# A change to a kernel

A Trainium2 kernel in Tile for eight cores. Each change is traced through the code before it is run; then its result is given, and at the end why.

## The inputs

From the reference program:

~~~python
kernel_name = 'mk_vit_tower_d1_tok_img1024_r4_df9e49'
~~~

The reference program's inputs, by name, type and shape, before any split over the cores:

~~~text
x: bfloat16 [64, 3, 224, 224]
L0_tok_W: bfloat16 [256, 768]
L0_tok_b: bfloat16 [256]
L0_attn_log_A: bfloat16 [256]
L0_attn_W_B: bfloat16 [256, 256]
L0_attn_b_B: bfloat16 [256]
L0_attn_W_C: bfloat16 [256, 256]
L0_attn_b_C: bfloat16 [256]
L0_attn_W_D: bfloat16 [256, 256]
L0_attn_b_D: bfloat16 [256]
L0_attn_log_dt: bfloat16 [1]
L0_ffn_in_proj_w: bfloat16 [768, 256]
L0_ffn_in_proj_b: bfloat16 [768]
L0_ffn_out_proj_w: bfloat16 [256, 256]
L0_ffn_out_proj_b: bfloat16 [256]
L0_ffn_ln1_g: bfloat16 [256]
L0_ffn_ln1_b: bfloat16 [256]
L0_ffn_ln2_g: bfloat16 [256]
L0_ffn_ln2_b: bfloat16 [256]
L0_ffn_wg: bfloat16 [256, 8]
L0_ffn_w1: bfloat16 [8, 256, 1024]
L0_ffn_b1: bfloat16 [8, 1024]
L0_ffn_w2: bfloat16 [8, 1024, 256]
L0_ffn_b2: bfloat16 [8, 256]
~~~

## The kernel

This version passes the check below. Parts that the changes do not touch are left out, as marked.

~~~python
import numpy as np
import concourse.bass as bass
import concourse.tile as tile
from concourse import mybir
from concourse.libnrt import ArmIdentity, PhysicalAddress, get_dma_mask_from_physical
from concourse.kernels.custom_comms.mesh import (
    tile_mesh_allgather_device,
    tile_mesh_alltoall_device,
)
F32, F16, BF = mybir.dt.float32, mybir.dt.float16, mybir.dt.bfloat16
AF, ALU, AX = mybir.ActivationFunctionType, mybir.AluOpType, mybir.AxisListType
G8 = [list(range(8))]
CAP, NT, NC, NP, NQ = 1568, 196, 26, 13, 208
EPS = 1e-5
GROUPS = [(0, 2), (2, 5), (5, 9), (9, 13)]
FIN = [(0, 2), (2, 5), (5, 7), (7, 9), (9, 11), (11, 13)]
def input_shard_spec():
    ax = ("core_a", "core_b", "hbm")
    return {
        "x": (ax, None, None, None),
        "L0_ffn_w1": (ax, None, None),
        "L0_ffn_b1": (ax, None),
        "L0_ffn_w2": (ax, None, None),
        "L0_ffn_b2": (ax, None),
    }
def _consts():
    k = np.arange(128)[:, None]
    m = np.arange(128)[None, :]
    ident = k == m
# ... lines 30 to 34 left out
    e01 = (k < 2) & (m >= 0)
    f16 = np.concatenate([ident, row, first, tri, dup, blk, e01, e01, e01, e01], 1).astype(np.float16)
    tab = np.zeros((8, 32), np.float32)
    for c in range(8):
        tab[c, 0:13] = [1.0 if 26 * c + 2 * t < NT else 0.0 for t in range(13)]
        tab[c, 16:24] = [1.0 if cc < c else 0.0 for cc in range(8)]
    return f16, tab
def kernel(tc, ins, outs):
    nc = tc.nc
    V, S, P, T, Q = nc.vector, nc.scalar, nc.gpsimd, nc.tensor, nc.sync
    ins = {k: v[:] for k, v in ins.items()}
    out = outs[0][:]
    big_np, tab_np = _consts()
    big_d = nc.inline_tensor(big_np, name="cst_big")
    tab_d = nc.inline_tensor(tab_np, name="cst_tab")
    hsnd = nc.dram_tensor("hsnd", [8, 8, NC, 256], BF)
    hrcv = nc.dram_tensor("hrcv", [8, 8, NC, 256], BF)
    gdr = nc.dram_tensor("gdr", [4, 32, 128], F16)
    pid = nc.sync.partition_id()
    with tc.sbuf_pool(name="const", bufs=1) as cp:
        A = tc.tile_pool(name="pa", bufs=1)
        ap_ = A.__enter__()
        big = cp.tile([128, 1280], F16, name="big")
        Q.dma_start(out=big[:, 0:128], in_=big_d[:, 0:128])
        x = ins["x"]
        xt = [ap_.tile([126, 3584], BF, name=f"X{t}") for t in range(3)]
        def load_x(t):
            n = 3 if t < 2 else 2
            xsrc = x[3 * t:3 * t + n].rearrange("i c (gh pr) w -> (i c gh) (pr w)", pr=16)
            for h in range(2):
                Q.dma_start(out=xt[t][0:n * 42, h * 1792:(h + 1) * 1792], in_=xsrc[:, h * 1792:(h + 1) * 1792])
        def load_rows(name, key, rows, pool=cp):
            t = pool.tile([128, rows // 128, ins[key].shape[-1]], BF, name=name)
            Q.dma_start(out=t[:], in_=ins[key].rearrange("(h p) k -> p h k", p=128))
            return t
        br = cp.tile([128, 4, 256], BF, name="br")
        P.memset(br[:], 0.0)
        def brow(slot, r, key):
            Q.dma_start(out=br[r:r + 1, slot, :], in_=ins[key].unsqueeze(0))
        def col(name, key, n):
            t = cp.tile([128, n // 128], BF, name=name)
            src = ins[key]
            src = src if src.ndim == 1 else src[0]
            Q.dma_start(out=t[:], in_=src.rearrange("(h p) -> p h", p=128))
            return t
        def bcast(name, key, n):
            t = cp.tile([128, n], BF, name=name)
            Q.dma_start(out=t[:], in_=ins[key].unsqueeze(0).partition_broadcast(128))
            return t
        Wsb = load_rows("Wsb", "L0_tok_W", 256, ap_)
        load_x(0)
        brow(0, 0, "L0_tok_b")
        Q.dma_start(out=big[:, 128:1280], in_=big_d[:, 128:1280])
        load_x(1)
        WB = load_rows("WB", "L0_attn_W_B", 256, ap_)
        WD = load_rows("WD", "L0_attn_W_D", 256, ap_)
        WC = load_rows("WC", "L0_attn_W_C", 256, ap_)
        brow(1, 0, "L0_attn_b_B")
        brow(2, 0, "L0_attn_b_C")
        brow(2, 1, "L0_attn_b_D")
        ldt = bcast("ldt", "L0_attn_log_dt", 1)
        lAc = col("lAc", "L0_attn_log_A", 256)
        load_x(2)
        WI = load_rows("WI", "L0_ffn_in_proj_w", 768, ap_)
        WO = load_rows("WO", "L0_ffn_out_proj_w", 256, ap_)
        WG = load_rows("WG", "L0_ffn_wg", 256)
        w1 = ap_.tile([128, 2, 1024], BF, name="w1")
        Q.dma_start(out=w1[:], in_=ins["L0_ffn_w1"][0].rearrange("(h p) k -> p h k", p=128))
        w2 = ap_.tile([128, 8, 256], BF, name="w2")
        Q.dma_start(out=w2[:], in_=ins["L0_ffn_w2"][0].rearrange("(h p) k -> p h k", p=128))
        inb = col("inb", "L0_ffn_in_proj_b", 768)
        g1c = col("g1c", "L0_ffn_ln1_g", 256)
        b1nc = col("b1nc", "L0_ffn_ln1_b", 256)
        brow(3, 0, "L0_ffn_out_proj_b")
        eb1 = col("eb1", "L0_ffn_b1", 1024)
        eb2 = col("eb2", "L0_ffn_b2", 256)
        g1b = bcast("g1b", "L0_ffn_ln1_g", 256)
        b1b = bcast("b1b", "L0_ffn_ln1_b", 256)
        g2b = bcast("g2b", "L0_ffn_ln2_g", 256)
        b2b = bcast("b2b", "L0_ffn_ln2_b", 256)
        tab = cp.tile([128, 32], F32, name="tab")
        Q.dma_start(out=tab[:], in_=tab_d[bass.ds(pid, 1), :].partition_broadcast(128))
        ident = big[:, 0:128]
        mrow = big[:, 128:256]
        mfirst = big[:, 256:384]
        mtri = big[:, 384:512]
        mdup = big[:, 512:640]
        e01 = big[:, 768:1280]
        identb = cp.tile([128, 128], BF, name="identb")
        V.tensor_copy(out=identb[:], in_=ident)
        nidentb = cp.tile([128, 128], BF, name="nidentb")
        V.tensor_scalar(nidentb[:], ident, -1.0, None, op0=ALU.mult)
        mh = cp.tile([128, 4], F32, name="mh")
        V.memset(mh[:], -0.5)
        def ln_scalars(pool, mv, n, w, tag, std=None):
            r = pool.tile([128, 3, 4], F32, tag=tag, name=tag)
            V.tensor_scalar(r[:n, 2, 0:w], mv[:, :, 1], EPS, None, op0=ALU.add)
            P.tensor_tensor(out=r[:n, 0, 0:w], in0=r[:n, 2, 0:w], in1=mh[:n, 0:w], op=ALU.pow)
            V.scalar_tensor_tensor(r[:n, 1, 0:w], mv[:, :, 0], -1.0, r[:n, 0, 0:w], op0=ALU.mult, op1=ALU.mult)
            if std is not None:
                V.tensor_tensor(out=std, in0=r[:n, 2, 0:w], in1=r[:n, 0, 0:w], op=ALU.mult)
            return r
        Vb = cp.tile([128, NC, 2, 128], F16, name="Vb")
        P.memset(Vb[:], 0.0)
        oh = cp.tile([128, 16, 8], F16, name="oh")
        pref = cp.tile([128, 8], F32, name="pref")
# ... lines 141 to 143 left out
        for g in range(4):
            gt = cp.tile([128, 16, 8], F16, name=f"gmp{g}")
            P.memset(gt[:], 0.0)
            gmp.append(gt)
        zr = cp.tile([128, 64, 2, NC], F16, name="zr")
        hh = cp.tile([128, NP, 256], BF, name="hh")
        W12 = cp.tile([128, 8, 514], F16, name="W12")
        WIT = cp.tile([128, 2, 768], BF, name="WIT")
        WOT = cp.tile([128, 2, 256], BF, name="WOT")
        wgs = cp.tile([128, 2, 8], F16, name="wgs")
        wgb = cp.tile([128, 8], F32, name="wgb")
        B12 = cp.tile([128, 4, 256], F16, name="B12")
        OBR = cp.tile([128, 256], F16, name="OBR")
        QT = cp.tile([128, 2, NP * 128], F16, name="QT")
        KT = cp.tile([128, 2, NP * 128], F16, name="KT")
        inb32 = cp.tile([128, 6], F32, name="inb32")
        g1c32 = cp.tile([128, 2], F32, name="g1c32")
        with tc.psum_pool(name="psa", bufs=3) as ps, tc.tile_pool(name="wk", bufs=3) as wp:
            def tp(dt=BF):
                return ps.tile([128, 1024], dt, tag="tp", name="tp")
            def mm():
                return ps.tile([128, 512], F32, tag="mm", name="mm", bufs=5)
            WT = ap_.tile([128, 3, 2, 256], BF, name="WT")
            XT = ap_.tile([128, 2, 4768], BF, name="XT")
            V.memset(XT[:, :, 4704:4768], 0.0)
            for q, js in ((0, (0, 1)), (1, (2,))):
                t = tp()
                for a, j in enumerate(js):
                    for h in range(2):
                        for e in range(2):
                            o = ((a * 2 + h) * 2 + e) * 128
                            T.transpose(t[:, o:o + 128], Wsb[:, e, j * 256 + h * 128:j * 256 + h * 128 + 128], identb[:])
                S.copy(out=WT[:, js[0]:js[-1] + 1].rearrange("p j h e -> p (j h e)"), in_=t[:, 0:len(js) * 512])
            XR = []
            for t in range(3):
                n = 126 if t < 2 else 84
                xr = ap_.tile([126, 2, 14, 128], BF, name=f"XR{t}")
                for h in range(2):
                    V.tensor_copy(out=xr[:n, h].rearrange("p g (r c) -> p g r c", r=8),
                                  in_=xt[t][:n, h * 1792:(h + 1) * 1792].rearrange("p (r g c) -> p g r c", r=8, g=14))
                XR.append(xr)
            def patches(t, h):
                n = 126 if t < 2 else 84
                for b in range(2):
                    pt = tp()
                    for w in range(7):
                        T.transpose(pt[:, w * n:(w + 1) * n], XR[t][:n, h, b * 7 + w, :], identb[:n, :n])
                    dst = XT[:, h, t * 1764:t * 1764 + n * 14].rearrange("p (a g) -> p a g", g=14)[:, :, b * 7:b * 7 + 7]
                    (V.tensor_copy if b and t == 0 else S.copy)(out=dst, in_=pt[:, 0:7 * n].rearrange("p (g a) -> p a g", g=7))
            def transposed(dst, src, ro, scale=None):
                for k in range(2):
                    pt = tp()
                    for r in range(ro):
                        T.transpose(pt[:, r * 128:(r + 1) * 128], src[:, r, k * 128:(k + 1) * 128], identb[:])
                    if scale is not None:
                        V.tensor_scalar(dst[:, k, :], pt[:, :ro * 128], scale, None, op0=ALU.mult)
                    else:
                        S.copy(out=dst[:, k, :], in_=pt[:, :ro * 128])
            WBT = ap_.tile([128, 2, 256], BF, name="WBT")
            WDT = ap_.tile([128, 2, 256], BF, name="WDT")
            WCT = ap_.tile([128, 2, 256], F16, name="WCT")
            coef = ap_.tile([128, 2, 2 * NQ], F32, name="coef")
            dt = cp.tile([128, 1], F32, name="dt")
            Ab = cp.tile([128, 2], F32, name="Ab")
            def ssm_weights():
                S.activation(out=dt[:], in_=ldt[:], func=AF.Exp)
                S.activation(out=Ab[:], in_=lAc[:], func=AF.Exp)
                V.tensor_scalar(Ab[:], Ab[:], dt[:], None, op0=ALU.mult)
                S.activation(out=Ab[:], in_=Ab[:], func=AF.Exp, scale=-1.0)
                P.memset(coef[:], 0.0)
                for h in range(2):
                    for i in range(2):
                        c = coef[:, h, i * NQ + 1:(i + 1) * NQ]
                        V.tensor_scalar(c, c, Ab[:, h:h + 1], None, op0=ALU.add)
                transposed(WBT, WB, 2)
                transposed(WDT, WD, 2)
                transposed(WCT, WC, 2, dt[:])
            u = ap_.tile([104, 8, 2, 256], F16, name="u")
            st1 = ap_.tile([104, 8, 2, 2], F32, name="st1")
            std1 = ap_.tile([104, 8, 2], F32, name="std1")
            dstd = ap_.tile([104, 8, 2, 104], F16, name="dstd")
            uT = ap_.tile([128, 2, 8, NQ], F16, name="uT")
            xs = ap_.tile([128, 2, 8, NQ], F16, name="xs")
            zsend = ap_.tile([128, 8, 8, 2, NC], F16, name="zsend")
            hs = ap_.tile([104, 8, 2, 256], BF, name="hs")
            def stats(dst_mv, src, n):
                b6 = wp.tile([128, 6], F32, tag="b6", name="b6", bufs=4)
                V.bn_stats(out=b6[:n, :], in_=src)
                V.bn_aggr(out=dst_mv, in_=b6[:n, :])
            def embed_a(img):
                m = mm()
                for hf in range(2):
                    o = m[:104, hf * 256:(hf + 1) * 256]
                    T.matmul(o, lhsT=e01[:, 0:104], rhs=br[:, 0, :], start=True, stop=False)
                    for k in range(6):
                        j, h = k % 3, k // 3
                        c0 = img * 588 + hf * 312 + j
                        T.matmul(o, lhsT=XT[:, h, c0:c0 + 310:3], rhs=WT[:, j, h, :], start=False, stop=(k == 5))
                for hf in range(2):
                    o = m[:104, hf * 256:(hf + 1) * 256]
                    stats(st1[:, img, hf, :], o, 104)
                r = ln_scalars(wp, st1[:, img], 104, 2, "ra", std1[:, img, :])
                for hf in range(2):
                    S.activation(out=u[:, img, hf, :], in_=m[:104, hf * 256:(hf + 1) * 256], func=AF.Identity, scale=r[:104, 0, hf:hf + 1], bias=r[:104, 1, hf:hf + 1])
                for hf in range(2):
                    P.tensor_scalar(dstd[:, img, hf, :], ident[:104, :104], std1[:, img, hf:hf + 1], None, op0=ALU.mult)
            def embed_b(img):
                t = tp(F16)
                for k in range(2):
                    for hf in range(2):
                        T.transpose(t[:, k * NQ + hf * 104:k * NQ + hf * 104 + 104], u[:, img, hf, k * 128:(k + 1) * 128], ident[:104, :104])
                V.tensor_copy(out=uT[:, :, img, :], in_=t[:, 0:2 * NQ].rearrange("p (k n) -> p k n", k=2))
            def scan(b):
                for h in range(2):
                    m = mm()
                    T.matmul(m[:, 0:2 * NQ], lhsT=br[:, 1, h * 128:(h + 1) * 128], rhs=e01[:, 0:2 * NQ], start=True, stop=False)
                    for k in range(2):
                        T.matmul(m[:, 0:2 * NQ], lhsT=WBT[:, k, h * 128:(h + 1) * 128], rhs=uT[:, k, 2 * b:2 * b + 2, :].rearrange("p a n -> p (a n)"), start=False, stop=(k == 1))
                    V.tensor_tensor_scan(out=xs[:, h, 2 * b:2 * b + 2, :].rearrange("p a n -> p (a n)"), data0=coef[:, h, :], data1=m[:, 0:2 * NQ], initial=0.0, op0=ALU.mult, op1=ALU.add)
            ZS = {}
            def out_a(img):
                m = mm()
                mv = wp.tile([104, 2, 2], F32, tag="mv", name="mv")
                for hf in range(2):
                    o = m[:104, hf * 256:(hf + 1) * 256]
                    n0 = hf * 104
                    T.matmul(o, lhsT=e01[:, 0:104], rhs=br[:, 2, :], start=True, stop=False)
                    T.matmul(o, lhsT=dstd[:, img, hf, :], rhs=u[:, img, hf, :], start=False, stop=False)
                    for k in range(2):
                        T.matmul(o, lhsT=uT[:, k, img, n0:n0 + 104], rhs=WDT[:, k, :], start=False, stop=False)
                    for k in range(2):
                        T.matmul(o, lhsT=xs[:, k, img, n0:n0 + 104], rhs=WCT[:, k, :], start=False, stop=(k == 1))
                for hf in range(2):
                    stats(mv[:, hf, :], m[:104, hf * 256:(hf + 1) * 256], 104)
                r = ln_scalars(wp, mv[:], 104, 2, "ra")
                zs = wp.tile([104, 2, 256], F16, tag="zs", name="zs")
                for hf in range(2):
                    S.activation(out=zs[:, hf, :], in_=m[:104, hf * 256:(hf + 1) * 256], func=AF.Identity, scale=r[:104, 0, hf:hf + 1], bias=r[:104, 1, hf:hf + 1])
                for hf in range(2):
                    S.activation(out=hs[:, img, hf, :], in_=m[:104, hf * 256:(hf + 1) * 256], func=AF.Identity, bias=st1[:, img, hf, 0:1])
                    Q.dma_start(out=hsnd[4 * hf:4 * hf + 4, img], in_=hs[:, img, hf, :])
                ZS[img] = zs
            def out_b(img):
                zs = ZS[img]
                tt = tp(F16)
                for k in range(2):
                    for hf in range(2):
                        T.transpose(tt[:, k * NQ + hf * 104:k * NQ + hf * 104 + 104], zs[:, hf, k * 128:(k + 1) * 128], ident[:104, :104])
                V.tensor_copy(out=zsend[:, :, img].rearrange("p c k n -> p k c n"), in_=tt[:, 0:2 * NQ].rearrange("p (k c n) -> p k c n", k=2, c=8))
            w12m = cp.tile([128, 514], F16, name="w12m")
            w1T = ap_.tile([128, 8, 256], BF, name="w1T")
            def merged_a():
                for q in range(2):
                    t = tp()
                    for k in range(2):
                        for f in range(4):
                            T.transpose(t[:, f * 256 + k * 128:f * 256 + k * 128 + 128], w1[:, k, (q * 4 + f) * 128:(q * 4 + f + 1) * 128], identb[:])
                    S.copy(out=w1T[:, q * 4:q * 4 + 4, :].rearrange("p f d -> p (f d)"), in_=t[:])
            def merged_b():
                for k in range(2):
                    m = mm()
                    for f in range(8):
                        T.matmul(m[:, 0:256], lhsT=w1T[:, f, k * 128:(k + 1) * 128], rhs=w2[:, f, :], start=(f == 0), stop=(f == 7))
                    V.tensor_scalar(w12m[:, k * 256:(k + 1) * 256], m[:, 0:256], g1c32[:, k:k + 1], None, op0=ALU.mult)
                hb = mm()
                for f in range(8):
                    for k in range(2):
                        T.matmul(hb[:, f:f + 1], lhsT=w1[:, k, f * 128:(f + 1) * 128], rhs=b1nc[:, k:k + 1], start=(k == 0), stop=(k == 1))
                hbT = ap_.tile([128, 8], BF, name="hbT")
                V.tensor_tensor(out=hbT[:], in0=hb[:, 0:8], in1=eb1[:], op=ALU.add)
                for d in range(2):
                    for f in range(8):
                        T.matmul(hb[:, 16 + d:17 + d], lhsT=w2[:, f, d * 128:(d + 1) * 128], rhs=hbT[:, f:f + 1], start=(f == 0), stop=(f == 7))
                V.tensor_tensor(out=w12m[:, 512:514], in0=hb[:, 16:18], in1=eb2[:], op=ALU.add)
            def attention_weights():
                V.tensor_copy(out=inb32[:], in_=inb[:])
                V.tensor_copy(out=g1c32[:], in_=g1c[:])
                m = mm()
                T.matmul(m[:, 0:256], lhsT=e01[:, 0:128], rhs=br[:, 3, :], start=True, stop=False)
                for k in range(2):
                    T.matmul(m[:, 0:256], lhsT=inb[:, 4 + k:5 + k].to_broadcast([128, 128]), rhs=WOT[:, k, :], start=False, stop=(k == 1))
                S.copy(out=OBR[:], in_=m[:, 0:256])
                for k in range(2):
                    V.tensor_scalar(wgs[:, k, :], WG[:, k, :], g1c32[:, k:k + 1], None, op0=ALU.mult)
                m = mm()
                for k in range(2):
                    T.matmul(m[:, 0:8], lhsT=b1nc[:, k:k + 1].to_broadcast([128, 128]), rhs=WG[:, k, :], start=(k == 0), stop=(k == 1))
                V.tensor_copy(out=wgb[:], in_=m[:, 0:8])
            with tc.manual_schedule(engines={mybir.EngineType.PE}):
                patches(0, 0)
                patches(0, 1)
                for n in range(8):
                    embed_a(n)
                    if n == 0:
                        ssm_weights()
                    if n < 2:
                        patches(1, n)
                    elif 3 <= n < 5:
                        patches(2, n - 3)
                    if n >= 1:
                        embed_b(n - 1)
                    if n >= 5:
                        out_b(n - 5)
                    if n >= 3:
                        out_a(n - 3)
                    if n == 5:
                        transposed(WOT, WO, 2)
                    if n >= 2 and n % 2 == 0:
                        scan(n // 2 - 1)
                out_a(5)
                embed_b(7)
                out_b(3)
                scan(3)
                transposed(WIT, WI, 6)
                out_b(4)
                attention_weights()
                out_a(6)
                out_a(7)
                out_b(5)
                merged_a()
                out_b(6)
                out_b(7)
                merged_b()
            tile_mesh_alltoall_device(tc, zr[:].rearrange("p (r l) k n -> p r (l k n)", r=8), zsend[:].rearrange("p c l k n -> p c (l k n)"), replica_groups=G8)
            tile_mesh_allgather_device(tc, W12[:], w12m[:], "R p f -> S p R f", replica_groups=G8)
            hin, hout = hsnd[:].rearrange("s l n d -> s (l n d)"), hrcv[:].rearrange("s l n d -> s (l n d)")
            tile_mesh_alltoall_device(tc, hout, hin, "R S F -> S R F", replica_groups=G8)
            for n2 in range(2):
                Q.dma_start(out=hh[n2 * 64:n2 * 64 + 64], in_=hrcv[:].rearrange("r l (t two) d -> two (r l) t d", two=2)[n2])
        A.__exit__(None, None, None)
        with tc.tile_pool(name="pc", bufs=1) as cc, tc.tile_pool(name="wc", bufs=2) as wc, tc.psum_pool(name="psc", bufs=2) as ps:
            def tp16():
                return ps.tile([128, 1024], F16, tag="tp", name="tp16")
            def mm():
                return ps.tile([128, 512], F32, tag="mm", name="mm", bufs=4)
            z1T = cc.tile([128, NP, 2, 128], F16, name="z1T")
            y1 = cc.tile([128, NP, 256], F16, name="y1")
            moe = cc.tile([128, NP, 256], F16, name="moe")
            b12t = cc.tile([128, 2, 4, 128], F16, name="b12t")
            P.memset(b12t[:], 0.0)
            def bias_columns():
                for d in range(2):
                    for t in range(4):
                        P.tensor_copy(out=b12t[:, d, t, t * 8:t * 8 + 8], in_=W12[:, :, 512 + d])
            def bias_rows():
                bt = tp16()
                for t in range(4):
                    for d in range(2):
                        T.transpose(bt[:, t * 256 + d * 128:t * 256 + d * 128 + 128], b12t[:, d, t, :], ident)
                S.copy(out=B12[:].rearrange("p t d -> p (t d)"), in_=bt[:])
            def inputs(g):
                a, b = GROUPS[g]
                np_ = b - a
                W = np_ * 128
                cols = slice(a * 128, b * 128)
                zv = zr[:].rearrange("p l k n -> p k n l")
                for dst, f0, eng in ((QT, 0, 0), (KT, 2, 1)):
                    for f in range(2):
                        m = mm()
                        for k in range(2):
                            T.matmul(m[:, 0:W], lhsT=WIT[:, k, (f0 + f) * 128:(f0 + f + 1) * 128], rhs=zv[:, k, 2 * a:2 * b], start=(k == 0), stop=(k == 1))
# ... lines 405 to 416 left out
            def scores(g):
                a, b = GROUPS[g]
                np_ = b - a
                W = np_ * 128
                sc = ps.tile([128, 2, 512], F32, tag="sc", name="sc", bufs=1)
# ... lines 422 to 428 left out
                mx = wc.tile([128, 2, 8], F32, tag="mx", name="mx")
                sv = sc[:, :, 0:W].rearrange("p h (a m) -> p h a m", m=64)
                V.tensor_reduce(out=mx[:, :, 0:2 * np_], in_=sv, axis=AX.X, op=ALU.max)
                sub = wc.tile([128, 2, 512], F32, tag="sub", name="sub", bufs=1)
                V.tensor_tensor(out=sub[:, :, 0:W].rearrange("p h (a m) -> p h a m", m=64), in0=sv, in1=mx[:, :, 0:2 * np_].unsqueeze(3).to_broadcast([128, 2, 2 * np_, 64]), op=ALU.subtract)
                ex = wc.tile([128, 8, 2, 64], F16, tag="ex", name="ex")
                S.activation(out=ex[:, 0:2 * np_].rearrange("p a h m -> p h a m"), in_=sub[:, :, 0:W].rearrange("p h (a m) -> p h a m", m=64), func=AF.Exp, scale=0.125)
                return ex
            def normalise(g, ex):
                np_ = GROUPS[g][1] - GROUPS[g][0]
                sm = wc.tile([128, 8, 2], F32, tag="sm", name="sm")
                V.tensor_reduce(out=sm[:, 0:2 * np_], in_=ex[:, 0:2 * np_], axis=AX.X, op=ALU.add)
                rs = wc.tile([128, 8, 2], F16, tag="rs", name="rs")
                with nc.allow_low_precision(reason="the weights it scales are float16"):
                    V.reciprocal(out=rs[:, 0:2 * np_], in_=sm[:, 0:2 * np_])
                V.tensor_tensor(out=ex[:, 0:2 * np_], in0=ex[:, 0:2 * np_], in1=rs[:, 0:2 * np_].unsqueeze(3).to_broadcast([128, 2 * np_, 2, 64]), op=ALU.mult)
            def values(g, ex):
                a, b = GROUPS[g]
                np_ = b - a
                W = np_ * 128
# ... lines 449 to 451 left out
                PT = wc.tile([128, 4, 2, 128], F16, tag="PT", name="PT")
                S.copy(out=PT[:, 0:np_].rearrange("p t a l -> p (t a l)"), in_=pt[:, 0:np_ * 256])
                OT = wc.tile([128, 2, 512], F16, tag="OT", name="OT")
# ... lines 455 to 461 left out
            def project_a(g, OT):
# ... lines 463 to 465 left out
                for t0 in range(0, np_, 2):
                    tn = min(2, np_ - t0)
                    ao = mm()
                    mv = wc.tile([128, 2, 2], F32, tag="mv", name="mvc", bufs=3)
# ... lines 470 to 477 left out
                    for t in range(t0, t0 + tn):
                        b6 = wc.tile([128, 6], F32, tag="b6", name="b6c", bufs=4)
                        V.bn_stats(out=b6[:], in_=ao[:, (t - t0) * 256:(t - t0) * 256 + 256])
                        V.bn_aggr(out=mv[:, t - t0, :], in_=b6[:])
                    r = wc.tile([128, 3, 4], F32, tag="rc", name="rc", bufs=3)
# ... lines 483 to 486 left out
            def project_c(g, parts):
                zs1 = []
                for t0, tn, ao, mv, r in parts:
                    V.scalar_tensor_tensor(r[:, 1, 0:tn], mv[:, 0:tn, 0], -1.0, r[:, 0, 0:tn], op0=ALU.mult, op1=ALU.mult)
                    for t in range(t0, t0 + tn):
                        z1 = wc.tile([128, 256], F16, tag="z1", name="z1", bufs=8)
                        S.activation(out=z1[:], in_=ao[:, (t - t0) * 256:(t - t0) * 256 + 256], func=AF.Identity, scale=r[:, 0, t - t0:t - t0 + 1], bias=r[:, 1, t - t0:t - t0 + 1])
                        zs1.append(z1)
                return zs1
            def project_b(g, zs1):
                a, b = GROUPS[g]
                np_ = b - a
                for t0 in range(0, np_, 2):
                    tn = min(2, np_ - t0)
                    pz = tp16()
                    for t in range(t0, t0 + tn):
                        for k in range(2):
                            T.transpose(pz[:, (t - t0) * 256 + k * 128:(t - t0) * 256 + k * 128 + 128], zs1[t][:, k * 128:(k + 1) * 128], ident)
                    V.tensor_copy(out=z1T[:, a + t0:a + t0 + tn].rearrange("p t k n -> p (t k n)"), in_=pz[:, 0:tn * 256])
            def residual(g, zs1, which=None):
                a, b = GROUPS[g]
                for t in which or range(b - a):
                    P.tensor_tensor(out=y1[:, a + t, :], in0=zs1[t][:], in1=g1b[:], op=ALU.mult)
                    P.tensor_tensor(out=y1[:, a + t, :], in0=y1[:, a + t, :], in1=b1b[:], op=ALU.add)
            def gating(g):
# ... lines 512 to 517 left out
                lgs = wc.tile([128, 4, 8], F32, tag="lgs", name="lgs")[:, 0:np_]
                V.tensor_tensor(out=lgs, in0=m[:, 0:np_ * 8].rearrange("p (t e) -> p t e", e=8), in1=wgb[:].unsqueeze(1).to_broadcast([128, np_, 8]), op=ALU.add)
                gm = wc.tile([128, 4], F32, tag="gm", name="gm")[:, 0:np_]
# ... lines 521 to 523 left out
                eq = wc.tile([128, 4, 8], F32, tag="eq", name="eq")[:, 0:np_]
                V.scalar_tensor_tensor(eq, lgs, 0.0, pref[:].unsqueeze(1).to_broadcast([128, np_, 8]), op0=ALU.is_ge, op1=ALU.mult)
                S.activation(out=lgs, in_=lgs, func=AF.Exp)
                gate = wc.tile([128, 4], F32, tag="gate", name="gate")[:, 0:np_]
# ... lines 528 to 533 left out
            def spread(g):
                np_ = GROUPS[g][1] - GROUPS[g][0]
                gt = tp16()
                T.transpose(gt[:, 0:128], gmp[g][:].rearrange("p t e -> p (t e)"), ident)
                gT = wc.tile([128, 128], F16, tag="gT", name="gT")
                S.copy(out=gT[:], in_=gt[:, 0:128])
                Q.dma_start(out=gdr[g, 0:np_ * 8], in_=gT[0:np_ * 8, :])
                gb = wc.tile([128, 4, 8, 128], F16, tag="gb", name="gb")
                Q.dma_start(out=gb[:, 0:np_].rearrange("p t e n -> p (t e n)"), in_=gdr[g:g + 1, 0:np_ * 8].rearrange("o a n -> o (a n)").partition_broadcast(128))
                return gT, gb
            def dispatch(g, t, eng):
                gb = G[g][1]
                a = GROUPS[g][0]
                xg = wc.tile([128, 8, 2, 128], F16, tag="xg", name="xg", bufs=4)
                eng.tensor_tensor(out=xg[:].rearrange("p e k n -> p k e n"), in0=z1T[:, a + t].unsqueeze(2).to_broadcast([128, 2, 8, 128]),
                                  in1=gb[:, t].unsqueeze(1).to_broadcast([128, 2, 8, 128]), op=ALU.mult)
                X[g, t] = xg
# ... lines 551 to 565 left out
            call = cc.tile([128, 8, 8], F16, name="call")
            def counts():
                m = mm()
                for t in range(NP):
                    T.matmul(m[:, 0:8], lhsT=mrow, rhs=oh[:, t, :], start=(t == 0), stop=(t == NP - 1))
                S.activation(out=warm[:], in_=gmp[3][:, 0, 0:1], func=AF.Sqrt)
                cnt = cc.tile([128, 8], F16, name="cnt")
                V.tensor_copy(out=cnt[:], in_=m[:, 0:8])
                tile_mesh_allgather_device(tc, call[:], cnt[:], "R p f -> S p R f", replica_groups=G8)
            def keeps():
# ... lines 576 to 580 left out
                ccm = cc.tile([128, 8, 8], F16, name="ccm")
# ... lines 582 to 586 left out
                kq = cc.tile([128, NP, 8], F32, name="kq")
                V.scalar_tensor_tensor(kq[:], lv, float(CAP), oh[:, 0:NP], op0=ALU.is_lt, op1=ALU.mult)
                kp = cc.tile([128, NP], F32, name="kp")
                V.tensor_reduce(out=kp[:], in_=kq[:], axis=AX.X, op=ALU.add)
                return kp
            every = cc.tile([128, 8, NP, 256], BF, name="every")
            ob = cc.tile([128, NP, 256], BF, name="ob")
            epst = cc.tile([128, 1], F32, name="epst")
            warm = cc.tile([128, 1], F32, name="warm")
# ... lines 596 to 601 left out
            def clear(g):
                a, b = GROUPS[g]
                for c in range(0, 8, 2):
                    P.memset(every[:, c:c + 2, a:b, :].bitcast(F32), 0.0)
            def skip(g):
                a, b = GROUPS[g]
                P.tensor_tensor(out=hh[:, a:b, :], in0=hh[:, a:b, :], in1=b2b[:].unsqueeze(1).to_broadcast([128, b - a, 256]), op=ALU.add)
            def mask(a, b):
                for t in range(a, b):
                    if t in late:
                        S.activation(out=moe[:, t, :], in_=moe[:, t, :], func=AF.Identity, scale=KP[0][:, t:t + 1])
            def final_a(a, b):
                np_ = b - a
                mv = wc.tile([128, 4, 2], F32, tag="mvd", name="mvd", bufs=3)
                v = wc.tile([128, 3, 256], F16, tag="v", name="v", bufs=3)
                for t in range(a, b):
                    V.tensor_tensor(out=v[:, t - a, :], in0=moe[:, t, :], in1=y1[:, t, :], op=ALU.add)
                return a, b, v, mv
            def final_t(a, b, v, mv):
                np_ = b - a
                b6 = wc.tile([128, 4, 6], F32, tag="b6d", name="b6d")
                for t in range(np_):
                    V.bn_stats(out=b6[:, t, :], in_=v[:, t, :])
                for t in range(np_):
                    V.bn_aggr(out=mv[:, t, :], in_=b6[:, t, :])
            def final_q(a, b, v, mv):
                np_ = b - a
                r = wc.tile([128, 4], F32, tag="rd", name="rd", bufs=3)
                S.activation(out=r[:, 0:np_], in_=mv[:, 0:np_, 1], func=AF.Sqrt, bias=epst[:])
                return a, b, v, mv, r
            def final_b(a, b, v, mv, r):
                np_ = b - a
                V.reciprocal(out=r[:, 0:np_], in_=r[:, 0:np_])
                y = wc.tile([128, 3, 256], BF, tag="y", name="y")
                for t in range(np_):
                    V.tensor_scalar(y[:, t, :], v[:, t, :], mv[:, t, 0:1], r[:, t:t + 1], op0=ALU.subtract, op1=ALU.mult)
                V.tensor_tensor(out=y[:, 0:np_], in0=y[:, 0:np_], in1=g2b[:].unsqueeze(1).to_broadcast([128, np_, 256]), op=ALU.mult)
                V.tensor_tensor(out=ob[:, a:b, :], in0=y[:, 0:np_], in1=hh[:, a:b, :], op=ALU.add)
            def send(gather, q, a, b):
                for arm in tc.SwitchCoreId([mybir.EngineType.Pool]):
                    rank = arm.logical % 8
                    dst = phys_of[arm.node_id_4, arm.logical - rank]
                    pa = PhysicalAddress.from_phys(dst, node_id=arm.node_id_4)
                    mask = get_dma_mask_from_physical(int(arm) % 128, dst)
                    gather.remote_dma(every[:, rank, a:b, :], ob[:, a:b, :], remote_sem=gather.sems[q], pid=pa.pnc, routing_id=pa.rid, dma_engine_mask=mask)
                    if rank == 0:
                        total = 0
                        for r in range(8):
                            total += get_dma_mask_from_physical(phys_of[arm.node_id_4, arm.logical + r], dst).bit_count()
                        gather.wait_inc(gather.sems[q], total, acquire=[every[:, :, a:b, :]])
            def store(a, b):
                for t in range(a, b):
                    C = 8 if t < 7 else 7
                    for n2 in range(2):
                        Q.dma_start(out=ov[n2, :, t:t + 13 * C - 12:13], in_=every[n2 * 64:n2 * 64 + 64, 0:C, t, :])
# ... lines 657 to 778 left out
~~~

## The check

Each version is built for the chip and then run in the instruction-level simulator with its race detector on. The run must end, and the outputs must be finite and agree with the reference within bounds. A version can fail by a data race, a semaphore race, a deadlock, NaN or inf, wrong values, a read of memory that it has not written, or a refusal by the build. The simulator fills memory that was never written with NaN and refuses most reads of bytes that still belong to an earlier tile. Tile gives a tile its slot at its first write; tiles of one tag take their slots in the order in which the code first writes them, while other ready work may be reordered; a deadlock over slots is found when the kernel is built. The race detector takes semaphore waits and drains, with what follows from them, as order. Queue order serves between TensorE's matmuls and transposes, except in the row-tile case below; on another engine it does not order a compute instruction's write after an earlier compute instruction's read, whatever the distance. It also counts as data races, when nothing orders them, two engines on one PSUM bank and 32-partition quadrant, reads included; two matmuls from different row tiles of one tiling mode into one bank and quadrant; and two Pool instructions in which different Q7 cores both read or both write the same 16 partitions, the cores being counted from each operand's start partition. A wait on an engine's compute instruction covers its earlier compute instructions. Most reads of SBUF or PSUM bytes last written under another tensor's name are refused, padding included.

## Change 1, to the kernel above

~~~diff
--- before.py
+++ after.py
@@ -71,16 +71,18 @@
         P.memset(br[:], 0.0)
         def brow(slot, r, key):
             Q.dma_start(out=br[r:r + 1, slot, :], in_=ins[key].unsqueeze(0))
-        def col(name, key, n):
+        def col(name, key, n, eng=Q):
             t = cp.tile([128, n // 128], BF, name=name)
             src = ins[key]
             src = src if src.ndim == 1 else src[0]
-            Q.dma_start(out=t[:], in_=src.rearrange("(h p) -> p h", p=128))
+            eng.dma_start(out=t[:], in_=src.rearrange("(h p) -> p h", p=128))
             return t
-        def bcast(name, key, n):
+        def bcast(name, key, n, eng=Q):
             t = cp.tile([128, n], BF, name=name)
-            Q.dma_start(out=t[:], in_=ins[key].unsqueeze(0).partition_broadcast(128))
+            eng.dma_start(out=t[:], in_=ins[key].unsqueeze(0).partition_broadcast(128))
             return t
+        ldt = bcast("ldt", "L0_attn_log_dt", 1, S)
+        lAc = col("lAc", "L0_attn_log_A", 256, S)
         Wsb = load_rows("Wsb", "L0_tok_W", 256, ap_)
         load_x(0)
         brow(0, 0, "L0_tok_b")
@@ -90,11 +92,10 @@
         WD = load_rows("WD", "L0_attn_W_D", 256, ap_)
         WC = load_rows("WC", "L0_attn_W_C", 256, ap_)
         brow(1, 0, "L0_attn_b_B")
-        brow(2, 0, "L0_attn_b_C")
-        brow(2, 1, "L0_attn_b_D")
-        ldt = bcast("ldt", "L0_attn_log_dt", 1)
-        lAc = col("lAc", "L0_attn_log_A", 256)
         load_x(2)
+        u = ap_.tile([114, 7, 2, 256], F16, name="u")
+        for r, key in ((112, "L0_attn_b_C"), (113, "L0_attn_b_D")):
+            P.dma_start(out=u[r:r + 1].rearrange("p j h e -> p (j h) e"), in_=ins[key].unsqueeze(0).unsqueeze(0).to_broadcast([1, 14, 256]))
         WI = load_rows("WI", "L0_ffn_in_proj_w", 768, ap_)
         WO = load_rows("WO", "L0_ffn_out_proj_w", 256, ap_)
         WG = load_rows("WG", "L0_ffn_wg", 256)
@@ -164,8 +165,7 @@
             def mm():
                 return ps.tile([128, 512], F32, tag="mm", name="mm", bufs=5)
             WT = ap_.tile([128, 3, 2, 256], BF, name="WT")
-            XT = ap_.tile([128, 2, 4768], BF, name="XT")
-            V.memset(XT[:, :, 4704:4768], 0.0)
+            XT = ap_.tile([128, 2, 4704], BF, name="XT")
             for q, js in ((0, (0, 1)), (1, (2,))):
                 t = tp()
                 for a, j in enumerate(js):
@@ -202,7 +202,7 @@
             WBT = ap_.tile([128, 2, 256], BF, name="WBT")
             WDT = ap_.tile([128, 2, 256], BF, name="WDT")
             WCT = ap_.tile([128, 2, 256], F16, name="WCT")
-            coef = ap_.tile([128, 2, 2 * NQ], F32, name="coef")
+            coef = ap_.tile([128, 2, 616], F32, name="coef")
             dt = cp.tile([128, 1], F32, name="dt")
             Ab = cp.tile([128, 2], F32, name="Ab")
             def ssm_weights():
@@ -212,84 +212,105 @@
                 S.activation(out=Ab[:], in_=Ab[:], func=AF.Exp, scale=-1.0)
                 P.memset(coef[:], 0.0)
                 for h in range(2):
-                    for i in range(2):
-                        c = coef[:, h, i * NQ + 1:(i + 1) * NQ]
-                        V.tensor_scalar(c, c, Ab[:, h:h + 1], None, op0=ALU.add)
+                    for i in range(0, 616, NT):
+                        c = coef[:, h, i + 1:min(i + NT, 616)]
+                        P.tensor_scalar(c, c, Ab[:, h:h + 1], None, op0=ALU.add)
                 transposed(WBT, WB, 2)
                 transposed(WDT, WD, 2)
                 transposed(WCT, WC, 2, dt[:])
-            u = ap_.tile([104, 8, 2, 256], F16, name="u")
-            st1 = ap_.tile([104, 8, 2, 2], F32, name="st1")
-            std1 = ap_.tile([104, 8, 2], F32, name="std1")
-            dstd = ap_.tile([104, 8, 2, 104], F16, name="dstd")
-            uT = ap_.tile([128, 2, 8, NQ], F16, name="uT")
-            xs = ap_.tile([128, 2, 8, NQ], F16, name="xs")
+            st1 = ap_.tile([112, 7, 2, 2], F32, name="st1")
+            std1 = ap_.tile([112, 7, 2], F32, name="std1")
+            dstd = ap_.tile([114, 7, 2, 112], F16, name="dstd")
+            P.memset(dstd[96:114], 1.0)
+            uT = ap_.tile([128, 2, 1568], F16, name="uT")
+            xs = ap_.tile([128, 2, 1568], F16, name="xs")
             zsend = ap_.tile([128, 8, 8, 2, NC], F16, name="zsend")
-            hs = ap_.tile([104, 8, 2, 256], BF, name="hs")
+            P.memset(zsend[:, 7, :, :, 14:NC], 0.0)
+            hs = ap_.tile([112, 7, 2, 256], BF, name="hs")
+            def pieces(t0, t1):
+                res = []
+                while t0 < t1:
+                    i, r = divmod(t0, NT)
+                    c, n = divmod(r, NC)
+                    m = min(t1, (i + 1) * NT) - t0
+                    if n == 0 and m >= NC:
+                        k = m // NC
+                        res.append((i, c, k, 0, NC, t0))
+                        t0 += k * NC
+                    else:
+                        k = min(m, NC - n)
+                        res.append((i, c, 1, n, k, t0))
+                        t0 += k
+                return res
             def stats(dst_mv, src, n):
                 b6 = wp.tile([128, 6], F32, tag="b6", name="b6", bufs=4)
                 V.bn_stats(out=b6[:n, :], in_=src)
                 V.bn_aggr(out=dst_mv, in_=b6[:n, :])
-            def embed_a(img):
+            def embed_a(j):
                 m = mm()
                 for hf in range(2):
-                    o = m[:104, hf * 256:(hf + 1) * 256]
-                    T.matmul(o, lhsT=e01[:, 0:104], rhs=br[:, 0, :], start=True, stop=False)
+                    o = m[:112, hf * 256:(hf + 1) * 256]
+                    T.matmul(o, lhsT=e01[:, 0:112], rhs=br[:, 0, :], start=True, stop=False)
                     for k in range(6):
-                        j, h = k % 3, k // 3
-                        c0 = img * 588 + hf * 312 + j
-                        T.matmul(o, lhsT=XT[:, h, c0:c0 + 310:3], rhs=WT[:, j, h, :], start=False, stop=(k == 5))
+                        jj, h = k % 3, k // 3
+                        c0 = j * 672 + hf * 336 + jj
+                        T.matmul(o, lhsT=XT[:, h, c0:c0 + 334:3], rhs=WT[:, jj, h, :], start=False, stop=(k == 5))
                 for hf in range(2):
-                    o = m[:104, hf * 256:(hf + 1) * 256]
-                    stats(st1[:, img, hf, :], o, 104)
-                r = ln_scalars(wp, st1[:, img], 104, 2, "ra", std1[:, img, :])
+                    stats(st1[:, j, hf, :], m[:112, hf * 256:(hf + 1) * 256], 112)
+                r = ln_scalars(wp, st1[:, j], 112, 2, "ra", std1[:, j, :])
                 for hf in range(2):
-                    S.activation(out=u[:, img, hf, :], in_=m[:104, hf * 256:(hf + 1) * 256], func=AF.Identity, scale=r[:104, 0, hf:hf + 1], bias=r[:104, 1, hf:hf + 1])
+                    S.activation(out=u[:112, j, hf, :], in_=m[:112, hf * 256:(hf + 1) * 256], func=AF.Identity, scale=r[:112, 0, hf:hf + 1], bias=r[:112, 1, hf:hf + 1])
                 for hf in range(2):
-                    P.tensor_scalar(dstd[:, img, hf, :], ident[:104, :104], std1[:, img, hf:hf + 1], None, op0=ALU.mult)
-            def embed_b(img):
+                    P.tensor_scalar(dstd[:112, j, hf, :], ident[:112, :112], std1[:, j, hf:hf + 1], None, op0=ALU.mult)
+            def embed_b(j):
                 t = tp(F16)
                 for k in range(2):
                     for hf in range(2):
-                        T.transpose(t[:, k * NQ + hf * 104:k * NQ + hf * 104 + 104], u[:, img, hf, k * 128:(k + 1) * 128], ident[:104, :104])
-                V.tensor_copy(out=uT[:, :, img, :], in_=t[:, 0:2 * NQ].rearrange("p (k n) -> p k n", k=2))
+                        T.transpose(t[:, k * 224 + hf * 112:k * 224 + hf * 112 + 112], u[:112, j, hf, k * 128:(k + 1) * 128], ident[:112, :112])
+                V.tensor_copy(out=uT[:, :, j * 224:(j + 1) * 224], in_=t[:, 0:448].rearrange("p (k n) -> p k n", k=2))
             def scan(b):
+                c0 = b * 448
+                w = min(448, 1568 - c0)
                 for h in range(2):
                     m = mm()
-                    T.matmul(m[:, 0:2 * NQ], lhsT=br[:, 1, h * 128:(h + 1) * 128], rhs=e01[:, 0:2 * NQ], start=True, stop=False)
+                    T.matmul(m[:, 0:w], lhsT=br[:, 1, h * 128:(h + 1) * 128], rhs=e01[:, 0:w], start=True, stop=False)
                     for k in range(2):
-                        T.matmul(m[:, 0:2 * NQ], lhsT=WBT[:, k, h * 128:(h + 1) * 128], rhs=uT[:, k, 2 * b:2 * b + 2, :].rearrange("p a n -> p (a n)"), start=False, stop=(k == 1))
-                    V.tensor_tensor_scan(out=xs[:, h, 2 * b:2 * b + 2, :].rearrange("p a n -> p (a n)"), data0=coef[:, h, :], data1=m[:, 0:2 * NQ], initial=0.0, op0=ALU.mult, op1=ALU.add)
+                        T.matmul(m[:, 0:w], lhsT=WBT[:, k, h * 128:(h + 1) * 128], rhs=uT[:, k, c0:c0 + w], start=False, stop=(k == 1))
+                    o = c0 % NT
+                    V.tensor_tensor_scan(out=xs[:, h, c0:c0 + w], data0=coef[:, h, o:o + w], data1=m[:, 0:w], initial=xs[:, h, c0 - 1:c0] if b else 0.0, op0=ALU.mult, op1=ALU.add)
             ZS = {}
-            def out_a(img):
+            def out_a(j):
                 m = mm()
-                mv = wp.tile([104, 2, 2], F32, tag="mv", name="mv")
+                mv = wp.tile([112, 2, 2], F32, tag="mv", name="mv")
                 for hf in range(2):
-                    o = m[:104, hf * 256:(hf + 1) * 256]
-                    n0 = hf * 104
-                    T.matmul(o, lhsT=e01[:, 0:104], rhs=br[:, 2, :], start=True, stop=False)
-                    T.matmul(o, lhsT=dstd[:, img, hf, :], rhs=u[:, img, hf, :], start=False, stop=False)
+                    o = m[:112, hf * 256:(hf + 1) * 256]
+                    n0 = j * 224 + hf * 112
+                    T.matmul(o, lhsT=dstd[:, j, hf, :], rhs=u[:, j, hf, :], start=True, stop=False)
                     for k in range(2):
-                        T.matmul(o, lhsT=uT[:, k, img, n0:n0 + 104], rhs=WDT[:, k, :], start=False, stop=False)
+                        T.matmul(o, lhsT=uT[:, k, n0:n0 + 112], rhs=WDT[:, k, :], start=False, stop=False)
                     for k in range(2):
-                        T.matmul(o, lhsT=xs[:, k, img, n0:n0 + 104], rhs=WCT[:, k, :], start=False, stop=(k == 1))
+                        T.matmul(o, lhsT=xs[:, k, n0:n0 + 112], rhs=WCT[:, k, :], start=False, stop=(k == 1))
                 for hf in range(2):
-                    stats(mv[:, hf, :], m[:104, hf * 256:(hf + 1) * 256], 104)
-                r = ln_scalars(wp, mv[:], 104, 2, "ra")
-                zs = wp.tile([104, 2, 256], F16, tag="zs", name="zs")
+                    stats(mv[:, hf, :], m[:112, hf * 256:(hf + 1) * 256], 112)
+                r = ln_scalars(wp, mv[:], 112, 2, "ra")
+                zs = wp.tile([112, 2, 256], F16, tag="zs", name="zs")
                 for hf in range(2):
-                    S.activation(out=zs[:, hf, :], in_=m[:104, hf * 256:(hf + 1) * 256], func=AF.Identity, scale=r[:104, 0, hf:hf + 1], bias=r[:104, 1, hf:hf + 1])
+                    S.activation(out=zs[:, hf, :], in_=m[:112, hf * 256:(hf + 1) * 256], func=AF.Identity, scale=r[:112, 0, hf:hf + 1], bias=r[:112, 1, hf:hf + 1])
                 for hf in range(2):
-                    S.activation(out=hs[:, img, hf, :], in_=m[:104, hf * 256:(hf + 1) * 256], func=AF.Identity, bias=st1[:, img, hf, 0:1])
-                    Q.dma_start(out=hsnd[4 * hf:4 * hf + 4, img], in_=hs[:, img, hf, :])
-                ZS[img] = zs
-            def out_b(img):
-                zs = ZS[img]
+                    S.activation(out=hs[:, j, hf, :], in_=m[:112, hf * 256:(hf + 1) * 256], func=AF.Identity, bias=st1[:, j, hf, 0:1])
+                    n0 = j * 224 + hf * 112
+                    for i, c, k, n, w, t in pieces(n0, n0 + 112):
+                        Q.dma_start(out=hsnd[c:c + k, i, n:n + w], in_=hs[t - n0:t - n0 + k * w, j, hf, :])
+                ZS[j] = zs
+            def out_b(j):
+                zs = ZS[j]
                 tt = tp(F16)
                 for k in range(2):
                     for hf in range(2):
-                        T.transpose(tt[:, k * NQ + hf * 104:k * NQ + hf * 104 + 104], zs[:, hf, k * 128:(k + 1) * 128], ident[:104, :104])
-                V.tensor_copy(out=zsend[:, :, img].rearrange("p c k n -> p k c n"), in_=tt[:, 0:2 * NQ].rearrange("p (k c n) -> p k c n", k=2, c=8))
+                        T.transpose(tt[:, k * 224 + hf * 112:k * 224 + hf * 112 + 112], zs[:, hf, k * 128:(k + 1) * 128], ident[:112, :112])
+                tv = tt[:, 0:448].rearrange("p (k n) -> p k n", k=2)
+                for i, c, k, n, w, t in pieces(j * 224, (j + 1) * 224):
+                    V.tensor_copy(out=zsend[:, c:c + k, i, :, n:n + w].rearrange("p c k n -> p k c n"), in_=tv[:, :, t - j * 224:t - j * 224 + k * w].rearrange("p k (c n) -> p k c n", c=k))
             w12m = cp.tile([128, 514], F16, name="w12m")
             w1T = ap_.tile([128, 8, 256], BF, name="w1T")
             def merged_a():
@@ -299,25 +320,28 @@
                         for f in range(4):
                             T.transpose(t[:, f * 256 + k * 128:f * 256 + k * 128 + 128], w1[:, k, (q * 4 + f) * 128:(q * 4 + f + 1) * 128], identb[:])
                     S.copy(out=w1T[:, q * 4:q * 4 + 4, :].rearrange("p f d -> p (f d)"), in_=t[:])
-            def merged_b():
-                for k in range(2):
-                    m = mm()
+            def merged_b(part):
+                if part == 0:
+                    V.tensor_copy(out=g1c32[:], in_=g1c[:])
+                k = part
+                m = mm()
+                for f in range(8):
+                    T.matmul(m[:, 0:256], lhsT=w1T[:, f, k * 128:(k + 1) * 128], rhs=w2[:, f, :], start=(f == 0), stop=(f == 7))
+                V.tensor_scalar(w12m[:, k * 256:(k + 1) * 256], m[:, 0:256], g1c32[:, k:k + 1], None, op0=ALU.mult)
+                hb = mm()
+                if part == 0:
                     for f in range(8):
-                        T.matmul(m[:, 0:256], lhsT=w1T[:, f, k * 128:(k + 1) * 128], rhs=w2[:, f, :], start=(f == 0), stop=(f == 7))
-                    V.tensor_scalar(w12m[:, k * 256:(k + 1) * 256], m[:, 0:256], g1c32[:, k:k + 1], None, op0=ALU.mult)
-                hb = mm()
-                for f in range(8):
-                    for k in range(2):
-                        T.matmul(hb[:, f:f + 1], lhsT=w1[:, k, f * 128:(f + 1) * 128], rhs=b1nc[:, k:k + 1], start=(k == 0), stop=(k == 1))
-                hbT = ap_.tile([128, 8], BF, name="hbT")
-                V.tensor_tensor(out=hbT[:], in0=hb[:, 0:8], in1=eb1[:], op=ALU.add)
-                for d in range(2):
-                    for f in range(8):
-                        T.matmul(hb[:, 16 + d:17 + d], lhsT=w2[:, f, d * 128:(d + 1) * 128], rhs=hbT[:, f:f + 1], start=(f == 0), stop=(f == 7))
-                V.tensor_tensor(out=w12m[:, 512:514], in0=hb[:, 16:18], in1=eb2[:], op=ALU.add)
+                        for k in range(2):
+                            T.matmul(hb[:, f:f + 1], lhsT=w1[:, k, f * 128:(f + 1) * 128], rhs=b1nc[:, k:k + 1], start=(k == 0), stop=(k == 1))
+                    V.tensor_tensor(out=hbT[:], in0=hb[:, 0:8], in1=eb1[:], op=ALU.add)
+                else:
+                    for d in range(2):
+                        for f in range(8):
+                            T.matmul(hb[:, 16 + d:17 + d], lhsT=w2[:, f, d * 128:(d + 1) * 128], rhs=hbT[:, f:f + 1], start=(f == 0), stop=(f == 7))
+                    V.tensor_tensor(out=w12m[:, 512:514], in0=hb[:, 16:18], in1=eb2[:], op=ALU.add)
+            hbT = ap_.tile([128, 8], BF, name="hbT")
             def attention_weights():
                 V.tensor_copy(out=inb32[:], in_=inb[:])
-                V.tensor_copy(out=g1c32[:], in_=g1c[:])
                 m = mm()
                 T.matmul(m[:, 0:256], lhsT=e01[:, 0:128], rhs=br[:, 3, :], start=True, stop=False)
                 for k in range(2):
@@ -332,38 +356,49 @@
             with tc.manual_schedule(engines={mybir.EngineType.PE}):
                 patches(0, 0)
                 patches(0, 1)
-                for n in range(8):
-                    embed_a(n)
-                    if n == 0:
-                        ssm_weights()
-                    if n < 2:
-                        patches(1, n)
-                    elif 3 <= n < 5:
-                        patches(2, n - 3)
-                    if n >= 1:
-                        embed_b(n - 1)
-                    if n >= 5:
-                        out_b(n - 5)
-                    if n >= 3:
-                        out_a(n - 3)
-                    if n == 5:
-                        transposed(WOT, WO, 2)
-                    if n >= 2 and n % 2 == 0:
-                        scan(n // 2 - 1)
+                embed_a(0)
+                ssm_weights()
+                embed_a(1)
+                patches(1, 0)
+                embed_b(0)
+                patches(1, 1)
+                embed_b(1)
+                scan(0)
+                embed_a(2)
+                patches(2, 0)
+                out_a(0)
+                embed_a(3)
+                patches(2, 1)
+                embed_b(2)
+                out_a(1)
+                embed_b(3)
+                scan(1)
+                embed_a(4)
+                out_b(0)
+                out_a(2)
+                embed_a(5)
+                out_b(1)
+                embed_b(4)
+                out_a(3)
+                embed_b(5)
+                scan(2)
+                embed_a(6)
+                out_b(2)
+                out_a(4)
+                transposed(WOT, WO, 2)
+                merged_a()
+                embed_b(6)
+                scan(3)
+                out_b(3)
                 out_a(5)
-                embed_b(7)
-                out_b(3)
-                scan(3)
                 transposed(WIT, WI, 6)
+                out_a(6)
                 out_b(4)
+                merged_b(0)
                 attention_weights()
-                out_a(6)
-                out_a(7)
                 out_b(5)
-                merged_a()
                 out_b(6)
-                out_b(7)
-                merged_b()
+                merged_b(1)
             tile_mesh_alltoall_device(tc, zr[:].rearrange("p (r l) k n -> p r (l k n)", r=8), zsend[:].rearrange("p c l k n -> p c (l k n)"), replica_groups=G8)
             tile_mesh_allgather_device(tc, W12[:], w12m[:], "R p f -> S p R f", replica_groups=G8)
             hin, hout = hsnd[:].rearrange("s l n d -> s (l n d)"), hrcv[:].rearrange("s l n d -> s (l n d)")
~~~

### Trace

1. Hunks in order.
 - `col` and `bcast` gain `eng`. `ldt` and `lAc` move to the front on the Scalar queue.
 - `br` slot 2 is no longer loaded. `u` becomes `[114, 7, 2, 256]` F16, with rows 112 and 113 filled by Pool DMAs.
 - `XT` loses 64 padding columns and its memset.
 - `coef` grows from 416 to 616 columns, and its adds go to Pool.
 - `st1`, `std1`, `dstd`, `uT`, `xs`, `hs` change from 8 images of 2×104 tokens to 7 groups of 2×112 tokens. `dstd[96:114]` and the tail of `zsend` are memset.
 - `pieces` is new, and `embed_*`, `scan` and `out_*` use flat token indices.
 - `merged_b` is split into two parts, and `g1c32` is written in part 0.
 - The PE order is written out by hand.

2. New DMAs into `u`. The destination view is `[1, 14, 256]`, and the source is `[256]` unsqueezed twice and broadcast to `[1, 14, 256]`, so the shapes agree. The inputs are BF (before the change the Sync queue loaded the same keys into a BF tile without a cast) and `u` is F16, so this DMA casts. The Trainium skill's DMA page ties a cast to descriptors generated by GpSimd, and `P.dma_start` is that. The repeated side is the source, which is allowed. ACT writes `u[:112]`, disjoint from rows 112 and 113.

3. The bias through `dstd`. `T.matmul(o, lhsT=dstd[:, j, hf, :], rhs=u[:, j, hf, :], start=True...)` contracts over 114 rows. Rows 112 and 113 of `dstd` hold 1.0, so b_C + b_D is added to every token, as the old `br` slot 2 did. Both operands are F16.

4. Could the Pool memset of `dstd[96:114]` race with `P.tensor_scalar(dstd[:112...])`? Counted from start 96, core 0 writes 96–111; counted from start 0, core 6 writes them. So queue order is not enough. The tensor_scalar reads `std1`, which Vector computes from `r[:n, 0, 0:w]`, the result of the Pool `pow`. The memset needs nothing and stands earlier in the code than the first `pow`. A Vector wait on `pow` covers earlier Pool instructions, and Pool then waits on Vector. The order exists with the memset issued before `pow`, and Tile tracks the overlapping write besides.

5. XT bounds. For j=6, hf=1, jj=2: c0 = 4032+336+2 = 4370, and the last read column is 4370+333 = 4703, inside 4704. The count is ceil(334/3) = 112. Group 2 reads columns 1344–2015, which need `patches(1, ·)`; both calls precede `embed_a(2)`. Group 5 reads 3360–4031, which need `patches(2, ·)` from 3528; both precede `embed_a(5)`. The removed memset is not missed, since 4704 columns are all written.

6. `scan`. The c0 values are 0, 448, 896, 1344; w is 448, 448, 448, 224; o is 0, 56, 112, 168. The largest end is o+w = 112+448 = 560 of 616. `coef` is zero at 0, 196, 392, 588, so coef[o+q] is zero exactly where (c0+q) mod 196 = 0. The first scan starts from 0.0, and later ones take `xs[:, h, c0-1:c0]`, a `[128, 1]` F16 pointer. The Vector page allows a pointer scalar at its own dtype. It was written by the previous scan of that h, a Vector read-after-write that Tile tracks. `m` is the only PSUM tensor.

7. PE order and slots. `scan(b)` follows `embed_b(2b)` and `embed_b(2b+1)`; `scan(3)` follows `embed_b(6)`. `out_a(0)` and `out_a(1)` follow `scan(0)`, `out_a(2)` and `out_a(3)` follow `scan(1)`, `out_a(4)` and `out_a(5)` follow `scan(2)`, and `out_a(6)` follows `scan(3)`. `zs` has three slots: `out_a(3)` reuses slot 0 after `out_b(0)`, `out_a(4)` slot 1 after `out_b(1)`, `out_a(5)` after `out_b(2)`, `out_a(6)` after `out_b(3)`. No cycle appears. PSUM stays at 3+5 = 8 banks.

8. `merged_b`. Part 0 runs after `merged_a`, writes `g1c32` before `attention_weights` reads it, and fills `hbT`; part 1 reads `hbT`. The name `hbT` is bound before either call. Part 1 multiplies by `g1c32[:, 1:2]`, written in part 0.

9. `pieces`. For 0–112: (0, 0, 4, 0, 26, 0), then (0, 4, 1, 0, 8, 104). For 112–224: (0, 4, 1, 8, 18, 112), (0, 5, 2, 0, 26, 130), (0, 7, 1, 0, 14, 182), then image 1: (1, 0, 1, 0, 26, 196), (1, 1, 1, 0, 2, 222). The last token, 1567, is image 7, r = 195, c = 7, n = 13. So c = 7 only ever gets n from 0 to 13.

10. Who now fills n = 14–25 at c = 7? For `zsend` it is `P.memset(zsend[:, 7, :, :, 14:NC], 0.0)`, so the first all-to-all reads written bytes, and Vector writes only n below 14 there.

11. The same question for `hsnd = nc.dram_tensor("hsnd", [8, 8, NC, 256], BF)`. Before, `hsnd[4 * hf:4 * hf + 4, img]` from 104 rows filled all 26 positions of every destination, padding included. Now the only printed writer is `hsnd[c:c + k, i, n:n + w]` over `pieces`. It leaves `hsnd[7, i, 14:26, :]` unwritten for every i: 8×12×256 elements on each core. The diff adds no fill for it.

12. Is it read? `hin` is `hsnd[:].rearrange("s l n d -> s (l n d)")`, all of it, and `tile_mesh_alltoall_device(tc, hout, hin, ...)` sends row 7 whole to core 7. There the DMA into `hh` takes all of `hrcv`, so pairs t = 7–12 of `hh` would get unwritten data. `skip` adds `b2b` to it on Pool, and `final_b` adds it into `ob`. `store` uses C = 7 for t ≥ 7, so core 7's share of those pairs does not reach `out`; the final output could still be finite. That does not undo the read of unwritten memory.

13. Other checks. `hs` DMA pieces keep element counts equal (for example `[1, 8, 256]` against `[8, 256]`). `tv` pieces stay within 448 columns. `coef` grows by 1.6 KB, while `u`, `dstd`, `uT`, `xs` and `hs` shrink or barely move. Of the partly left-out functions, nothing seen fills `hsnd`, and lines 657–778 are not visible.

14. Weighing. Index arithmetic, order and biases close. What remains is `hsnd[7, :, 14:26, :]`, read by the second all-to-all on every schedule without a printed writer. The forecast is a read of never-written memory. The way out is that the stray values are dropped by `store` and nothing on the way objects.

Verdict before the run: it reads memory that it has not written, or goes out of bounds (chance of passing: 21 in 100).

### Result

The version produced NaN or inf.

~~~text
concourse.bass_interp.WorkerFailure: Worker process crashed during simulation: 1 (exit code 1), 3 (exit code 1), 4 (exit code 1), 5 (exit code 1), 6 (exit code 1), 8 (exit code 1)
Worker 1 raised bass_rust.NonfiniteError: hsnd has 24576 nan elements, 46.15384615384615%
(The other workers' errors are in this exception's `raised`, and on stderr.)
~~~

## Trying a fix

Step 11 found this fault. The message's 24576 NaN elements of `hsnd` are its 8×12×256 for `hsnd[7, :, 14:26, :]`, and 46.15% is 12 of 26 positions in row 7. A repair must write these before the second all-to-all; `br` slot 2, now all zero, supplies them.

~~~diff
--- before.py
+++ after.py
@@ -227,4 +227,6 @@
             zsend = ap_.tile([128, 8, 8, 2, NC], F16, name="zsend")
             P.memset(zsend[:, 7, :, :, 14:NC], 0.0)
+            for img in range(8):
+                Q.dma_start(out=hsnd[7, img, 14:NC], in_=br[0:12, 2, :])
             hs = ap_.tile([112, 7, 2, 256], BF, name="hs")
             def pieces(t0, t1):
~~~

Eight DMAs write `[12, 256]` zeros of matching BF dtype into the gap, disjoint from every range that `pieces` gives. The all-to-all reads `hsnd`, so Tile should order it after them, as it does for the existing writes. No new tile is needed, and `br` outlives the phase. The remaining risk is a second fault behind the NaN, in the attention over the zero padding or in left-out lines; this seems the smaller weight. Chance of passing: 82 in 100.

The patched version passed the check.

The pass confirms that zeros from `br` slot 2 close the gap in `hsnd` and that no second fault hid behind it in the simulator; the patched version was not run on a chip. The patch cures the read of unwritten memory without adding order between existing instructions or taking back any of the change. Its price is eight small DMAs per core. By the printed code, the values stored in `out` do not depend on these zeros, so the patch meets the check's rule and would change nothing that is stored.

## Why change 1 failed

The check's rule decides the case: memory never written holds NaN, and the all-to-all on `hin` sends row 7 of `hsnd` whole. Before the change, `hsnd[4 * hf:4 * hf + 4, img]` took 104 rows per half and so wrote all 208 positions.

On a chip the stale bytes would be carried into `hh` and dropped by `store` with `C = 8 if t < 7 else 7`, not run; only the checker objects.

The trace in hindsight. Step 11 decided it, with step 9's token walk behind it. Step 12 foresaw that `store` discards the affected pairs, which the code bears out, and that the read would still be a fault. The result settles the doubt left in steps 13 and 14: nothing in the left-out lines filled this part of `hsnd` before it was read. Step 2's statement that the inputs are BF was inferred from uncast loads, and neither run contradicts it, since the patched version passed with the same DMAs.

To carry over. When a change packs padded tokens densely, check every buffer that is still sent or read whole for padding the old layout filled as a by-product; here `zsend` got a memset and `hsnd` got nothing.
